# A change to a kernel

A Trainium2 kernel in raw Bass. Each change is traced through the code before it is run; then its result is given, and at the end why.

## The inputs

From the reference program:

~~~python
kernel_name = 'mk_flamingo_gated_d1_seqx_r4_5ca045'
~~~

The reference program's inputs, by name, type and shape:

~~~text
x: float32 [8, 256, 256]
ctx_768: float32 [8, 77, 192]
g_xattn: float32 [1]
g_ffn: float32 [1]
L0_xattn_wq: float32 [256, 256]
L0_xattn_bq: float32 [256]
L0_xattn_wk: float32 [192, 256]
L0_xattn_bk: float32 [256]
L0_xattn_wv: float32 [192, 256]
L0_xattn_bv: float32 [256]
L0_xattn_wo: float32 [256, 256]
L0_xattn_bo: float32 [256]
L0_ffn_gate_w: float32 [2, 256]
L0_ffn_w1: float32 [2, 256, 1024]
L0_ffn_b1: float32 [2, 1024]
L0_ffn_w2: float32 [2, 1024, 256]
L0_ffn_b2: float32 [2, 256]
L0_ffn_sw1: float32 [256, 1024]
L0_ffn_sb1: float32 [1024]
L0_ffn_sw2: float32 [1024, 256]
L0_ffn_sb2: float32 [256]
~~~

## The kernel

This version passes the check below. Parts that the changes do not touch are left out, as marked.

~~~python
from contextlib import ExitStack
import concourse.bass as bass
from concourse import mybir
F32 = mybir.dt.float32
F32R = mybir.dt.float32r
I32 = mybir.dt.int32
U32 = mybir.dt.uint32
ALU = mybir.AluOpType
ACT = mybir.ActivationFunctionType
AX_X = mybir.AxisListType.X
P = 128
BATCHES, SEQ, DIM = 8, 256, 256
KEYS, CROSS = 77, 192
HEADS = 16
HEAD_DIM = DIM // HEADS
HIDDEN = 1024
EXPERTS = 2
# ... lines 18 to 22 left out
TOKENS = BATCHES * SEQ
TILES = TOKENS // P
TB = SEQ // P
KC = DIM // P
GROUPS = KC
HG = HEADS // GROUPS
GK = HG * KEYS
HALF = GK // 2
HH = HG // 2
HR = P // 2
CHUNKS = -(-GK // P)
TURNS = GROUPS * CHUNKS // 2
PAIRS = HG // 2
HP = PAIRS // 2
PK = 2 * KEYS
LEFT = PK - P
ROWS = [P] * PAIRS + [PAIRS * LEFT]
PD = 2 * HEAD_DIM
CK = 96
CKC = CROSS // CK
HC = HIDDEN // P
HB = 4
YH = 4 * KEYS
TP = 4
PTOK = TP * P
RT = 2
RTOK = RT * P
RTILES = TOKENS // RTOK
MOST_ROUNDS = RTILES + 1
ROW = DIM + 1
V_B1 = GROUPS
VECS = V_B1 + (1 + EXPERTS) * HC
NO_TOKEN = 1 << 14
WARM = (10, 5)
# ... lines 57 to 62 stand in the diff
TILE0 = [TB * u[0] for u in UNITS]
TURN2S = [1 if len(u) == 1 else KC for u in UNITS]
TURN2_0 = [sum(TURN2S[:u]) for u in range(len(UNITS) + 1)]
TILES_AS = [sum(UNIT_TILES[u % 2:u:2]) for u in range(len(UNITS) + 2)]
CHUNKS_SHARED = len(UNITS) * HC
LO_ON_POOL = (1, 4, 5)
FOLDED = {2, 4, 11, 12, 16, 19, 25, 29, 30, 31}
SORTED_BANK = 0
PE_ORDER = """
# ... lines 72 to 115 left out
    n2l.3.0.0 ot.1.1 n2l.3.1.1 ad.2 val.7.0 hl.24 x1.7.1 s2.4 wl.5 wl.4 hl.26 hl.27 pl.3.0 hl.30 ch.4 hl.31
    n2l.4.0.1 pl.4.0 seam ad.3 hl.32 hl.34 hl.35 hl.38 xsl.0 hl.39 ad.4
"""
POOL_ORDER = """
    bl.0 bl.1 bl.2 bl.3 klo.0.0 klo.0.1 klo.1.0 klo.1.1 di.0.0 ql.1 rp.0 rp.1 rp.2 di.0.1 rp.3 di.0.2 bc di.0.3
    bi.0 di.1.0 ql.2 di.1.1 bi.1 di.1.2 bi.2 di.1.3 ql.3 bi.3 di.2.0 bi.4 di.2.1 bi.5 ro.0.0 ql.4 ro.0.1 di.2.2
    ro.0.2 di.2.3 ro.0.3 bi.6 di.3.0 bi.7 di.3.1 ql.5 di.3.2 hl.1 di.3.3 hl.4 di.4.0 hl.5 ro.1.0 ro.1.1 ro.1.2
    di.4.1 ro.1.3 di.4.2 ql.6 di.4.3 di.5.0 hl.9 di.5.1 di.5.2 scat.0 hl.12 ql.7 di.5.3 hl.13 di.6.0 ro.2.0
    ro.2.1 di.6.1 ro.2.2 di.6.2 ro.2.3 scat.1 di.6.3 di.7.0 scat.2 hl.17 di.7.1 di.7.2 di.7.3 hl.20 hl.21 ro.3.0
# ... lines 125 to 132 stand in the diff
        step, *at = word.split(".")
        yield step, [int(n) for n in at]
def lo_count(q, on_pool):
    return sum((n % HC in LO_ON_POOL) == on_pool for n in range(q + 1))
LO_DVE = lo_count(CHUNKS_SHARED - 1, False)
LO_POOL = lo_count(CHUNKS_SHARED - 1, True)
def folded_count(quarter):
    return sum(n < quarter for n in FOLDED)
def build(nc, x, ctx_768, g_xattn, g_ffn, wq, bq, wk, bk, wv, bv, wo, bo,
          gate_w, w1, b1, w2, b2, sw1, sb1, sw2, sb2, out):
    k_dram = nc.dram_tensor("k_dram", (P, 2 * GROUPS, BATCHES * KEYS), F32).ap()
    sorted_dram = nc.dram_tensor("sorted_dram", (TOKENS + RTOK, ROW), F32).ap()
    part_dram = nc.dram_tensor("part_dram", (TOKENS, DIM), F32).ap()
    def tiled(rows):
        return rows.rearrange("(t p) d -> p t d", p=P)
    x_rows = tiled(x.rearrange("b s d -> (b s) d"))
    ctx = ExitStack()
    with ctx:
        def sem(name):
            return ctx.enter_context(nc.semaphore(name))
        def sb(name, shape, dt=F32, scope=ctx):
            return scope.enter_context(nc.sbuf_tensor(name, shape, dt))
        x_all = sb("x_all", [P, TILES, DIM])
        xn2 = sb("xn2", [P, 2, TP, ROW])
        x2T = [sb(f"x2T_{n}", [P, KC * PTOK], F32R) for n in ("hi", "lo")]
        h32 = sb("h32", [P, 2, PTOK])
        hT = [sb(f"hT_{n}", [P, HB, PTOK], F32R) for n in ("hi", "lo")]
# ... lines 160 to 168 left out
        gate_rows = sb("gate_rows", [P, EXPERTS, DIM])
        gate_diff = sb("gate_diff", [P, DIM])
        gate_term = sb("gate_term", [P, TP, DIM])
        bias_rows = sb("bias_rows", [P, 2, DIM])
# ... lines 173 to 183 left out
        before = sb("before", [P, P])
# ... lines 185 to 191 left out
        relu_b1 = sb("relu_b1", [P, EXPERTS, HC])
        other_sum = sb("other_sum", [P, EXPERTS, DIM])
# ... lines 194 to 200 left out
        plan = sb("plan", [P, 5])
        plan_int = sb("plan_int", [P, 5], I32)
        half_slot = sb("half_slot", [P, 1])
        half_drop = sb("half_drop", [P, 1])
        place_int = sb("place_int", [P, 2, TP], U32)
        att = ExitStack()
        q_sb = [sb(f"q_{n}", [P, 2, GROUPS, SEQ], F32R, scope=att) for n in ("hi", "lo")]
        k_own = sb("k_own", [P, 2, 2 * GROUPS, HH, KEYS], F32R, scope=att)
# ... lines 209 to 220 stand in the diff
        smax = sb("smax", [P, 2, 4, HG], scope=att)
        rsum = sb("rsum", [P, 2, 4, HG], scope=att)
        rinv = sb("rinv", [P, 2, 4, HG], scope=att)
        att.close()
        ew = sb("ew", [P, EXPERTS, 4, KC * HIDDEN], F32R)
        ew1_sb = [[ew[:, e, n, :].rearrange("p (k h) -> p k h", k=KC) for n in range(2)] for e in range(EXPERTS)]
        ew2_sb = [[ew[:, e, 2 + n, :].rearrange("p (k d) -> p k d", k=HC) for n in range(2)] for e in range(EXPERTS)]
        xs = sb("xs", [P, RT, ROW])
# ... lines 229 to 232 left out
        part = sb("part", [P, RT, DIM])
        final = sb("final", [P, RT, DIM])
        other_row = sb("other_row", [P, EXPERTS, DIM])
        half_b1 = sb("half_b1", [P, HC])
        half_other = sb("half_other", [P, DIM])
        half_token = sb("half_token", [P, 2], U32)
        half_part = sb("half_part", [P, DIM])
        half_final = sb("half_final", [P, DIM])
        wqo_in = stage[:, 0, 0:2 * KC * DIM].rearrange("p (w k d) -> p w k d", w=2, k=KC)
        wk_sb = stage[0:CK + 1, 0, 1024:1536].rearrange("p (k d) -> p k d", k=CKC)
        wv_sb = stage[0:CK + 1, 0, 1536:2048].rearrange("p (k d) -> p k d", k=CKC)
# ... lines 244 to 253 stand in the diff
        y_ps = ctx.enter_context(nc.psum_tensor("y_ps", [P, TP, DIM], F32))
        consts_made = sem("consts_made")
        head_made = sem("head_made")
        before_made = sem("before_made")
        numbers_made = sem("numbers_made")
        empty_made = sem("empty_made")
        cleared = [sem(f"cleared_{n}") for n in ("k", "v")]
        iotas = sem("iotas")
# ... lines 262 to 276 left out
        wqo_hi = sem("wqo_hi")
# ... lines 278 to 280 left out
        rows_ready = sem("rows_ready")
# ... lines 282 to 289 left out
        v_32 = sem("v_32")
        v_in = [sem(f"v_in{n}") for n in range(2)]
# ... lines 292 to 294 left out
        other_step = [sem(f"other_step{n}") for n in range(EXPERTS)]
# ... lines 296 to 316 left out
        o_ps = sem("o_ps")
        o_hi = sem("o_hi")
        o_lo = sem("o_lo")
# ... lines 320 to 380 left out
        def score_heads(quarter):
            return score_banks(quarter)[:, :, 0:HALF].rearrange("p n (h k) -> p n h k", k=KEYS)
        def heads_of(b, k):
            return probs[:, b % 2, k, :].rearrange("p (n q k i) -> p n i q k", n=2, q=2, i=HP)
        def by_head(rows):
            return rows.rearrange("p (n i q) -> p n i q", n=2, q=2)
        def value_bank(j):
            return y_ps[0:KEYS, 2 * (j % 2):2 * (j % 2) + 2, :].rearrange("p t d -> p (t d)")
# ... lines 389 to 393 left out
        def _(sp):
# ... lines 395 to 402 left out
            sp.dma_start(wv_sb[0:CK, :, :], wv.rearrange("(k p) d -> p k d", p=CK)).then_inc(wv_in, 16)
            sp.dma_start(wv_sb[CK:CK + 1, 0, :], bv.rearrange("(o d) -> o d", o=1)).then_inc(wv_in, 16)
# ... lines 405 to 407 left out
            def keys_out(half):
                sp.wait_ge(k_hi, GROUPS * (half + 1))
                sp.wait_ge(k_lo, GROUPS * (half + 1))
                cols = slice(half * YH, (half + 1) * YH)
                sp.dma_start(k_dram[:, :, cols], k_parts[:, :, :, cols].rearrange("p m g n -> p (m g) n")
                             ).then_inc(k_out[half], 16)
            def keys_in(b):
                n = b % 2
                if b <= 2:
                    sp.wait_ge(cleared[0], 1)
                else:
                    sp.wait_ge(s_ready, 4 * (b - 1))
                sp.wait_ge(k_out[b // 4], 16)
                for h in range(HG):
# ... lines 422 to 447 stand in the diff
                    sp.wait_ge(kT_ps, 2 * GROUPS)
                    sp.wait_ge(v_ps, BATCHES // 2)
                elif n == 1:
                    sp.wait_ge(s_ready, 4)
                else:
                    sp.wait_ge(w_hi[n - 2], 1)
                    sp.wait_ge(w_lo[n - 2], 1)
                if n == 5:
# ... lines 456 to 459 left out
            def fill():
                sp.wait_ge(empty_made, 2)
                rows = sorted_dram[TOKENS:TOKENS + RTOK, :].rearrange("(t p) d -> p t d", p=P)
                sp.dma_start(rows, empty_rows[:, :, :]).then_inc(filled, 16)
            part_rows = tiled(part_dram)
            def store_part(u):
                sp.wait_ge(y_out, u + 1)
                tiles = slice(TILE0[u], TILE0[u] + UNIT_TILES[u])
                sp.dma_start(part_rows[:, tiles, :], x_all[:, tiles, :]).then_inc(part_out, 16)
            def load_sorted(tile):
                rows = sorted_dram[bass.ds(tile * RTOK, RTOK), :].rearrange("(t p) d -> p t d", p=P)
                sp.dma_start(xs[:, :, :], rows).then_inc(xs_in, 16)
            for step, at in walk(SP_ORDER):
                if step == "kw":
                    keys_out(*at)
                if step == "kr":
                    keys_in(*at)
                if step == "vr":
                    values_in(*at)
                if step == "wd":
                    weights_in(*at)
                if step == "fl":
                    fill()
                if step == "ps":
                    store_part(*at)
                if step == "xs":
                    sp.wait_ge(proj_ps, BATCHES)
# ... lines 487 to 511 left out
            sp.dma_start(xs[:, 0, :], sorted_dram[bass.ds(shared_half * P, P), :]).then_inc(xs_in, 16)
# ... lines 513 to 518 left out
        def _(pool):
            nc.gpsimd.memset(ident[:, :], 0.0).then_inc(iotas, 1)
            nc.gpsimd.memset(own_head[:, :], 1.0).then_inc(iotas, 1)
            pool.wait_ge(iotas, 2)
            nc.gpsimd.affine_select(out=ident[:, :], in_=ident[:, :], compare_op=ALU.not_equal, fill=1.0, base=0,
                                    pattern=[[-1, P]], channel_multiplier=1).then_inc(consts_made, 1)
            nc.gpsimd.affine_select(out=own_head[:, :], in_=own_head[:, :], compare_op=ALU.is_ge, fill=0.0, base=0,
                                    pattern=[[-HEAD_DIM, HG]], channel_multiplier=1).then_inc(iotas, 1)
            pool.wait_ge(iotas, 3)
# ... lines 528 to 535 stand in the diff
            nc.gpsimd.memset(before[:, :], 1.0).then_inc(iotas, 1)
            nc.gpsimd.memset(zero_tile[:, :], 0.0).then_inc(iotas, 1)
            nc.gpsimd.memset(empty_rows[:, :, :], 0.0).then_inc(iotas, 1)
            nc.gpsimd.iota(seams[:, :], pattern=[[P, TILES]], base=0, channel_multiplier=0,
                           allow_small_or_imprecise_dtypes=True).then_inc(iotas, 1)
            nc.gpsimd.iota(number[:, :], pattern=[[P, TILES]], base=0, channel_multiplier=1,
                           allow_small_or_imprecise_dtypes=True).then_inc(numbers_made, 1)
            nc.gpsimd.iota(flip[:, :], pattern=[[-P, TILES]], base=TOKENS - 1, channel_multiplier=-1,
                           allow_small_or_imprecise_dtypes=True).then_inc(numbers_made, 1)
            pool.wait_ge(iotas, 8)
            nc.gpsimd.affine_select(out=before[:, :], in_=before[:, :], compare_op=ALU.is_gt, fill=0.0, base=0,
# ... lines 547 to 552 stand in the diff
                                   gate_w.rearrange("e d -> (e d)").partition_broadcast(P)).then_inc(gate_in, 16)
                elif n == 3:
                    pool.dma_start(b2_rows, b2.rearrange("e d -> (e d)").partition_broadcast(P)).then_inc(rows_loaded, 16)
                else:
                    pool.dma_start(bias_rows[:, n - 1, :], (bo, sb2)[n - 1].partition_broadcast(P)).then_inc(rows_loaded, 16)
            def scale_biases():
                pool.wait_ge(rows_loaded, 16 * 3)
                pool.wait_ge(gains_ready, 1)
                for n in range(EXPERTS):
                    nc.gpsimd.tensor_tensor(bias_rows[:, 1, :], bias_rows[:, 1, :],
                                            b2_rows[:, n * DIM:(n + 1) * DIM], ALU.add).then_inc(biases, 1)
                    pool.wait_ge(biases, n + 1)
                for n in range(2):
                    nc.gpsimd.tensor_scalar(bias_rows[:, n, :], bias_rows[:, n, :], gains[:, n:n + 1], None,
                                            ALU.mult).then_inc(rows_ready, 1)
            def bias_x(b):
                if b == 0:
                    pool.wait_ge(rows_ready, 2)
# ... lines 571 to 574 left out
            def keys_lo(half, g):
                n = half * GROUPS + g
                pool.wait_ge(k_32, n + 1)
                pool.wait_ge(k_hi, n + 1)
                cols = slice(half * YH, (half + 1) * YH)
                nc.gpsimd.tensor_tensor(k_parts[:, 1, g, cols].bitcast(F32R), k32[:, g, cols], k_parts[:, 0, g, cols],
# ... lines 581 to 585 left out
            def divide(b, k):
                pool.wait_ge(p_rinv, 4 * b + k + 1)
                pq = heads_of(b, k)
                inverse = by_head(rinv[:, b % 2, k, :]).unsqueeze(4).to_broadcast([P, 2, HP, 2, KEYS])
                nc.gpsimd.tensor_tensor(pq, pq, inverse, ALU.mult).then_inc(p_ready, 1)
            def scatter(u):
# ... lines 592 to 597 left out
                nc.gpsimd.tensor_copy(xn2[:, n, 0:tiles, DIM:ROW].rearrange("p t o -> p (t o)"),
# ... lines 599 to 607 left out
            def hidden_lo(q):
                width = UNIT_TILES[q // HC] * P
                pool.wait_ge(h_32, q + 1)
                nc.gpsimd.tensor_tensor(hT[1][:, q % HB, 0:width], h32[:, q % 2, 0:width], hT[0][:, q % HB, 0:width],
                                        ALU.subtract).then_inc(h_lo_pool, 1)
            def weights_lo(n):
                pool.wait_ge(w_hi[n], 1)
                hi, lo = weights(n)
                for piece in range(4):
                    cols = slice(piece * PTOK, (piece + 1) * PTOK)
                    ins = nc.gpsimd.tensor_tensor(lo[:, cols], stage[:, n % 2, cols], hi[:, cols], ALU.subtract)
# ... lines 619 to 635 left out
            def refine1(part):
                if part == 0:
                    pool.wait_ge(seeds1, 3)
                tiles = slice(TB * LN_GROUPS[2][0], TB * (LN_GROUPS[2][-1] + 1))
                refine(mv, rstd, nt, shift, tiles, root1[2], 4 * part, part)
            def refine2(u, part):
                if part == 0:
                    pool.wait_ge(seed2, 3 * (u + 1))
                tiles = slice(TILE0[u], TILE0[u] + UNIT_TILES[u])
# ... lines 645 to 668 left out
            pool.wait_ge(proj_ps, BATCHES)
            nc.gpsimd.memset(part[:, :, :], 0.0).then_inc(part_clear, 1)
            pool.wait_ge(other_scaled, 1)
            nc.gpsimd.tensor_tensor(other_row[:, :, :], other_row[:, :, :],
                                    bias_rows[:, 1, :].unsqueeze(1).to_broadcast([P, EXPERTS, DIM]), ALU.add
# ... lines 674 to 678 left out
            first = pool.value_load(plan_int[0:1, FIRST:FIRST + 1], min_val=1, max_val=RTILES)
# ... lines 680 to 705 left out
            with pool.Fori(0, first) as j:
                routed(j, 0)
            with pool.Fori(first, rounds) as j:
# ... lines 709 to 724 left out
        def _(act):
            act.dma_start(y_sb, ctx_768.rearrange("b s d -> s b d")).then_inc(context_in, 16)
            act.dma_start(wk_sb[CK:CK + 1, 0, :], bk.rearrange("(o d) -> o d", o=1)).then_inc(wk_in, 16)
            act.dma_start(wk_sb[0:CK, :, :], wk.rearrange("(k p) d -> p k d", p=CK)).then_inc(wk_in, 16)
            def context_turned(n):
                act.wait_ge(yT_ps, n + 1)
                nc.scalar.activation(yT[0:CK, n // 2, (n % 2) * YH:(n % 2 + 1) * YH],
                                     (s_ps[0:CK, n, 0:YH] if n < 2 else
                                      y_ps[0:CK, 2 * n - 4:2 * n - 2, :].rearrange("p t d -> p (t d)")[:, 0:YH]),
                                     ACT.Copy).then_inc(yT_sb, 1)
            def vectors():
                act.wait_ge(vecs_ps, 1)
                nc.scalar.activation(bq_sb[:, :], bank[1][:, 0:GROUPS], ACT.Copy, scale=HEAD_DIM ** -0.5)
                nc.scalar.activation(vec_cols[:, :], bank[1][:, 0:VECS], ACT.Copy).then_inc(vecs_rdy, 1)
            def cut_wqo(n):
                act.wait_ge((wq_in, wo_in)[n], 16)
                nc.scalar.activation(wqo_sb[0][:, n, :, :], wqo_in[:, n, :, :], ACT.Copy).then_inc(wqo_hi, 1)
            def key_bank(half, g):
                return (h_ps[:, g, 0:YH] if half == 0 else
                        y_ps[:, 2 * g:2 * g + 2, :].rearrange("p t d -> p (t d)")[:, 0:YH])
            def keys(half, g, rounded):
                act.wait_ge(kT_ps, half * GROUPS + g + 1)
                if half == 0:
                    act.wait_ge(k_diag_rdy, g + 1)
                cols = slice(half * YH, (half + 1) * YH)
                to = k_parts[:, 0, g, cols].bitcast(F32R) if rounded else k32[:, g, cols]
# ... lines 751 to 757 stand in the diff
                if b >= 2:
                    act.wait_ge(xnT_ps, b - 1)
                for t in range(TB):
                    n = b * TB + t
                    ins = nc.scalar.activation(xn[:, b % 2, t, :], x_all[:, n, :], ACT.Identity,
                                               scale=rstd[:, n:n + 1], bias=shift[:, n:n + 1])
                ins.then_inc(xn_ready, 1)
            def inputs(b, m):
# ... lines 766 to 768 left out
                nc.scalar.activation(xnT[0][:, :, :].rearrange("p k s -> p (k s)"), bank[m][:, :], ACT.Copy
                                     ).then_inc(xnT_hi, 1)
            def queries(b, m):
                act.wait_ge(vecs_rdy, 1)
                act.wait_ge(q_ps, b + 1)
                if b == 0:
                    act.wait_ge(yT_ps, 2 * CKC)
                elif b >= 2:
                    act.wait_ge(q_lo, b - 1)
                to = qT if b == 0 else q32
                for g in range(GROUPS):
                    ins = nc.scalar.activation(to[:, g, :], bank[m][:, g * SEQ:(g + 1) * SEQ], ACT.Identity,
                                               bias=bq_sb[:, g:g + 1], scale=HEAD_DIM ** -0.5)
                ins.then_inc(q_32 if b else q_hi, 1)
            def queries_hi(b):
# ... lines 784 to 786 left out
                nc.scalar.activation(q_sb[0][:, b % 2, :, :], q32[:, :, :], ACT.Copy).then_inc(q_hi, 1)
            def exponents(b, k):
                quarter = 4 * b + k
                to = probs[:, b % 2, k, :]
                if quarter not in FOLDED:
                    act.wait_ge(s_shifted, quarter + 1 - folded_count(quarter))
                    nc.scalar.activation(to, to, ACT.Exp).then_inc(p_exp, 1)
# ... lines 794 to 800 left out
                for h in range(HG):
                    keys = slice(h % HH * KEYS, (h % HH + 1) * KEYS)
# ... lines 803 to 806 left out
            def turned(b, u, m):
                act.wait_ge(pT_ps, TURNS * b + u + 1)
                if b >= 1 and u == 0:
                    act.wait_ge(o_ps, b)
                nc.scalar.activation(pT[:, 2 * u:2 * u + 2, :].rearrange("p c s -> p (c s)"), bank[m][:, :], ACT.Copy
                                     ).then_inc(pT_sb, 1)
            def attended(b, m):
                act.wait_ge(o_ps, b + 1)
                if b >= 1:
                    act.wait_ge(proj_ps, b)
                nc.scalar.activation(oT[0][:, :, :].rearrange("p g s -> p (g s)"), bank[m][:, :], ACT.Copy
                                     ).then_inc(o_hi, 1)
            def normalise2(u):
# ... lines 820 to 825 left out
                for t in range(UNIT_TILES[u]):
                    n = TILE0[u] + t
                    ins = nc.scalar.activation(xn2[:, u % 2, t, 0:DIM], x_all[:, n, :], ACT.Identity,
                                               scale=rstd2[:, n:n + 1], bias=shift2[:, n:n + 1])
                ins.then_inc(xn2_ready, 1)
            def turned2(u, kc, m):
                act.wait_ge(x2T_ps, TURN2_0[u] + kc + 1)
                act.wait_ge(h_in_ps, HC * u)
                nc.scalar.activation(x2T[0][:, kc * PTOK:(kc + 1) * PTOK], bank[m][:, :], ACT.Copy).then_inc(x2T_hi, 1)
# ... lines 835 to 840 stand in the diff
                    act.wait_ge(y_used, q - HB + 1)
                nc.scalar.activation(hT[0][:, q % HB, 0:width], h_ps[:, q % 2, 0:width], ACT.Relu,
                                     bias=b1_sb[:, 0, c:c + 1]).then_inc(h_hi, 1)
                if q >= 2:
                    on_pool = (q - 2) % HC in LO_ON_POOL
                    act.wait_ge(h_lo_pool if on_pool else h_lo, lo_count(q - 2, on_pool))
                nc.scalar.activation(h32[:, q % 2, 0:width], h_ps[:, q % 2, 0:width], ACT.Relu,
                                     bias=b1_sb[:, 0, c:c + 1]).then_inc(h_32, 1)
            def weights_hi(n):
# ... lines 850 to 857 stand in the diff
            def sorted_hi(j, m):
                act.wait_ge(proj_ps, BATCHES)
                act.wait_ge(xsT_ps, j + 1)
                nc.scalar.activation(xsT[0][:, bass.ds(j % 2, 1), :, :].rearrange("p o k s -> p (o k s)"),
                                     bank[m][:, :], ACT.Copy).then_inc(xsT_hi, 1)
            def others(m):
                act.wait_ge(other_ps, 1)
                act.wait_ge(proj_ps, BATCHES)
                nc.scalar.activation(other_row[:, :, :].rearrange("p e d -> p (e d)"), bank[m][:, :], ACT.Copy,
# ... lines 867 to 913 left out
            first = act.value_load(plan_int[0:1, FIRST:FIRST + 1], min_val=1, max_val=RTILES)
            rounds = act.value_load(plan_int[0:1, ROUNDS:ROUNDS + 1], min_val=RTILES, max_val=MOST_ROUNDS)
            def hidden(j, c, e):
# ... lines 917 to 922 left out
                nc.scalar.activation(h32[:, c % 2, 0:RTOK], hidden_bank(c % 4)[:, 0:RTOK], ACT.Relu,
# ... lines 924 to 929 left out
            with act.Fori(0, first) as j:
                routed(j, 0)
            with act.Fori(first, rounds) as j:
                routed(j, 1)
            act.wait_ge(half_in, 16 * 2)
            for c in range(HC):
# ... lines 936 to 940 left out
                nc.scalar.activation(hT[0][:, c % HB, 0:P], h32[:, c % 2, 0:P],
# ... lines 942 to 944 left out
                nc.scalar.activation(h32[:, c % 2, P:2 * P], h32[:, c % 2, 0:P], ACT.Relu, bias=half_b1[:, c:c + 1]
                                     ).then_inc(half_32, 1)
        @block.vector
        def _(dve):
# ... lines 949 to 960 left out
            def group_tiles(n):
                return slice(TB * LN_GROUPS[n][0], TB * (LN_GROUPS[n][-1] + 1))
            def unit_tiles(u):
                return slice(TILE0[u], TILE0[u] + UNIT_TILES[u])
# ... lines 965 to 998 left out
            def seed1():
                dve.wait_ge(var_ready, BATCHES)
# ... lines 1001 to 1008 left out
            def keys_diagonal(g):
                dve.wait_ge(head_made, 1)
                dve.wait_ge(kT_ps, g + 1)
                nc.vector.tensor_tensor(k_diag[:, g, :, :], h_ps[:, g, 0:KEYS].unsqueeze(1).to_broadcast([P, HG, KEYS]),
                                        own_head[:, :].unsqueeze(2).to_broadcast([P, HG, KEYS]), ALU.mult
                                        ).then_inc(k_diag_rdy, 1)
            def gate_difference():
                dve.wait_ge(gate_in, 16)
                nc.vector.tensor_tensor(gate_diff[:, :], gate_rows[:, 1, :], gate_rows[:, 0, :], ALU.subtract
                                        ).then_inc(gate_cut, 1)
            def cut_bias():
                dve.wait_ge(vecs_rdy, 1)
                nc.vector.tensor_scalar(relu_b1[:, :, :], b1_sb[:, 1:1 + EXPERTS, :], 0.0, None, ALU.max
                                        ).then_inc(rb_cut, 1)
            def other_sums(e, part):
                n = 3 + 2 * e
# ... lines 1025 to 1030 stand in the diff
                        nc.vector.tensor_scalar(other_sum[:, e, :], w2_in[:, c, :], scale, None, ALU.mult
                                                ).then_inc(other_step[e], 1)
                        continue
                    dve.wait_ge(other_step[e], c)
                    nc.vector.scalar_tensor_tensor(out=other_sum[:, e, :], in0=w2_in[:, c, :], scalar=scale,
                                                   in1=other_sum[:, e, :], op0=ALU.mult, op1=ALU.add
                                                   ).then_inc(other_step[e], 1)
            def inputs_lo(b, m):
                dve.wait_ge(xnT_hi, b + 1)
                nc.vector.tensor_tensor(xnT[1][:, :, :].rearrange("p k s -> p (k s)"), bank[m][:, :],
# ... lines 1041 to 1046 left out
            def shifted(b, k):
# ... lines 1048 to 1053 left out
                m = by_head(smax[:, b % 2, k, :]).unsqueeze(4).to_broadcast([P, 2, HP, 2, KEYS])
# ... lines 1055 to 1062 left out
            def attended_lo(b, m):
                dve.wait_ge(o_hi, b + 1)
                nc.vector.tensor_tensor(oT[1][:, :, :].rearrange("p g s -> p (g s)"), bank[m][:, :],
                                        oT[0][:, :, :].rearrange("p g s -> p (g s)"), ALU.subtract).then_inc(o_lo, 1)
            def add_attention(b, m):
# ... lines 1068 to 1070 left out
                rows = x_all[:, b * TB:(b + 1) * TB, :].rearrange("p t d -> p (t d)")
                nc.vector.scalar_tensor_tensor(out=rows, in0=bank[m][:, :], scalar=gains[:, 0:1], in1=rows,
                                               op0=ALU.mult, op1=ALU.add).then_inc(x1_ready, 1)
                dve.wait_ge(x1_ready, b + 1)
                for t in range(b * TB, (b + 1) * TB):
                    ins = nc.vector.bn_stats(stats2[:, t, :], x_all[:, t, :])
                ins.then_inc(stats2_rdy, 1)
            def turned2_lo(u, kc, m):
                dve.wait_ge(x2T_hi, TURN2_0[u] + kc + 1)
                cols = slice(kc * PTOK, (kc + 1) * PTOK)
                nc.vector.tensor_tensor(x2T[1][:, cols], bank[m][:, :], x2T[0][:, cols], ALU.subtract
# ... lines 1082 to 1087 stand in the diff
                    ins = nc.vector.scalar_tensor_tensor(
                        out=gate_term[:, t, :], in0=xn2[:, u % 2, t, 0:DIM], scalar=1.0, in1=gate_diff[:, :], op0=ALU.mult,
                        op1=ALU.mult, accum_out=gate_sb[:, t:t + 1])
                ins.then_inc(gate_rdy, 1)
                dve.wait_ge(gate_rdy, u + 1)
                dve.wait_ge(numbers_made, 2)
                dve.wait_ge(counts_ps, u)
                nc.vector.tensor_scalar(chosen[:, 0:tiles], gate_sb[:, 0:tiles], 0.0, None, ALU.is_gt
                                        ).then_inc(chosen_rdy, 1)
# ... lines 1097 to 1102 left out
            def place(u, m):
# ... lines 1104 to 1111 left out
                nc.vector.tensor_tensor_scan(running[:, 1:tiles + 1], bank[m][:, 128:128 + tiles], zero_tile[:, 0:tiles],
                                             running[:, 0:1], ALU.add, ALU.add).then_inc(rank_step, 1)
                dve.wait_ge(rank_step, 5 * u + 4)
                nc.vector.tensor_tensor(rank1[:, 0:tiles], bank[m][:, 64:64 + tiles], running[:, 0:tiles], ALU.add
# ... lines 1116 to 1153 left out
            def shared_lo(q):
                width = UNIT_TILES[q // HC] * P
                dve.wait_ge(h_32, q + 1)
                nc.vector.tensor_tensor(hT[1][:, q % HB, 0:width], h32[:, q % 2, 0:width], hT[0][:, q % HB, 0:width],
                                        ALU.subtract).then_inc(h_lo, 1)
            def add_shared(u):
                dve.wait_ge(y_used, HC * (u + 1))
                dve.wait_ge(xn2_ready, u + 1)
                for t in range(0, UNIT_TILES[u], TB):
                    rows = x_all[:, TILE0[u] + t:TILE0[u] + t + TB, :].rearrange("p t d -> p (t d)")
                    ins = nc.vector.scalar_tensor_tensor(
                        out=rows, in0=y_ps[:, t:t + TB, :].rearrange("p t d -> p (t d)"), scalar=gains[:, 1:2],
                        in1=rows, op0=ALU.mult, op1=ALU.add)
# ... lines 1167 to 1171 left out
            def sorted_lo(j, m):
                dve.wait_ge(xsT_hi, j + 1)
                nc.vector.tensor_tensor(xsT[1][:, bass.ds(j % 2, 1), :, :].rearrange("p o k s -> p (o k s)"),
                                        bank[m][:, :],
                                        xsT[0][:, bass.ds(j % 2, 1), :, :].rearrange("p o k s -> p (o k s)"),
                                        ALU.subtract).then_inc(xsT_lo, 1)
            nc.vector.memset(yT[CK:CK + 1, 0, :], 1.0).then_inc(ones_row, 1)
            nc.vector.memset(k_own[:, :, :, :, :].rearrange("p n c h k -> p (n c h k)").bitcast(F32), 0.0
                             ).then_inc(cleared[0], 1)
# ... lines 1181 to 1231 left out
            first = dve.value_load(plan_int[0:1, FIRST:FIRST + 1], min_val=1, max_val=RTILES)
            rounds = dve.value_load(plan_int[0:1, ROUNDS:ROUNDS + 1], min_val=RTILES, max_val=MOST_ROUNDS)
            def routed(j, e):
                q = CHUNKS_SHARED + j * HC
                for c in range(HC):
                    dve.wait_ge(h_32, q + c + 1)
                    nc.vector.tensor_tensor(hT[1][:, c % HB, 0:RTOK], h32[:, c % 2, 0:RTOK], hT[0][:, c % HB, 0:RTOK],
                                            ALU.subtract).then_inc(h_lo, 1)
                    if c == 0:
                        dve.wait_ge(xs_in, 16 * (j + 1))
                        dve.wait_ge(gathered, 32 * j)
                        nc.vector.tensor_copy(gather_token[:, :], xs[:, :, DIM:ROW].rearrange("p t o -> p (t o)")
# ... lines 1244 to 1258 left out
            with dve.Fori(0, first) as j:
                routed(j, 0)
            with dve.Fori(first, rounds) as j:
                routed(j, 1)
            def half_hidden(c):
# ... lines 1264 to 1268 left out
                nc.vector.tensor_reduce(out=h32[:, c % 2, 0:P],
                                        in_=hidden_bank(c % 4)[:, 0:2 * P].rearrange("p (m s) -> p s m", m=2),
                                        axis=AX_X, op=ALU.add).then_inc(half_sum, 1)
            def half_hidden_lo(c):
                dve.wait_ge(half_32, c + 1)
                nc.vector.tensor_tensor(hT[1][:, c % HB, 0:P], h32[:, c % 2, P:2 * P], hT[0][:, c % HB, 0:P],
# ... lines 1275 to 1277 left out
            nc.vector.tensor_copy(half_token[:, 0:1], xs[:, 0, DIM:ROW]).then_inc(half_ids, 1)
            dve.wait_ge(seam_step, SEAM_OPS + 4)
            nc.vector.tensor_tensor(half_token[:, 1:2], xs[:, 0, DIM:ROW], half_drop[:, :], ALU.add).then_inc(half_ids, 1)
# ... lines 1281 to 1290 left out
        def _(pe):
            def mm(out_, lhsT, rhs, start, stop, **kw):
                return nc.tensor.matmul(out_, lhsT, rhs, start=start, stop=stop, **kw)
            def cut(out_, lhs, rhs, start, stop, **kw):
                for n, (a, b) in enumerate(((0, 0), (1, 0), (0, 1))):
                    ins = mm(out_, lhs(a), rhs(b), start and n == 0, stop and n == 2, **kw)
# ... lines 1297 to 1302 left out
            def context_turn(n):
# ... lines 1304 to 1306 left out
                to = s_ps[0:CK, n, :] if n < 2 else y_ps[0:CK, 2 * n - 4:2 * n - 2, :].rearrange("p t d -> p (t d)")
                for q in range(4):
                    ins = nc.tensor.transpose(to[:, q * KEYS:(q + 1) * KEYS],
                                              y_sb[:, (n % 2) * 4 + q, (n // 2) * CK:(n // 2 + 1) * CK],
                                              ident[0:KEYS, 0:KEYS])
                ins.then_inc(yT_ps, 1)
            def vectors():
                pe.wait_ge(consts_made, 1)
                pe.wait_ge(vecs_in, 16 * 3)
                nc.tensor.transpose(bank[1][:, 0:VECS], vec_rows[:, :], ident[0:VECS, 0:VECS]).then_inc(vecs_ps, 1)
            def keys(half, g):
                pe.wait_ge(wk_in, 32)
                pe.wait_ge(ones_row, 1)
                pe.wait_ge(yT_sb, 3 + half)
                to = (h_ps[:, g, 0:YH] if half == 0 else
                      y_ps[:, 2 * g:2 * g + 2, :].rearrange("p t d -> p (t d)")[:, 0:YH])
                if half == 1:
                    pe.wait_ge(yT_sb, 4)
                for k in range(CKC):
                    rows = slice(0, CK + 1 if k == 0 else CK)
                    ins = mm(to, wk_sb[rows, k, g * P:(g + 1) * P], yT[rows, k, half * YH:(half + 1) * YH], k == 0,
                             k == CKC - 1)
                ins.then_inc(kT_ps, 1)
            def values_in(j):
                pe.wait_ge(wv_in, 32)
                pe.wait_ge(yT_sb, 4)
                if j < 2:
                    pe.wait_ge(k_32, GROUPS + j + 1)
                    pe.wait_ge(k_hi, GROUPS + j + 1)
                else:
                    pe.wait_ge(v_32, j - 1)
                for n in range(2):
                    for k in range(CKC):
                        b, rows = 2 * j + n, slice(0, CK + 1 if k == 0 else CK)
                        ins = mm(value_bank(j)[:, n * DIM:(n + 1) * DIM], yT[rows, k, b * KEYS:(b + 1) * KEYS],
                                 wv_sb[rows, k, :].rearrange("p (g m d) -> p m g d", g=GROUPS, m=2), k == 0,
                                 k == CKC - 1)
                ins.then_inc(v_ps, 1)
            def inputs(b, m):
# ... lines 1346 to 1348 left out
                for kc in range(KC):
                    for t in range(TB):
                        ins = nc.tensor.transpose(bank[m][:, kc * SEQ + t * P:kc * SEQ + (t + 1) * P],
                                                  xn[:, b % 2, t, kc * P:(kc + 1) * P], ident[:, :])
                ins.then_inc(xnT_ps, 1)
            def queries(b, m):
# ... lines 1355 to 1357 left out
                for g in range(GROUPS):
                    for kc in range(KC):
                        ins = cut(bank[m][:, g * SEQ:(g + 1) * SEQ],
# ... lines 1361 to 1368 left out
            def scores(b, k):
# ... lines 1370 to 1381 left out
                if b == 0:
                    pe.wait_ge(k_diag_rdy, g + 1)
                    for half in range(2):
                        ins = mm(s_to[:, half, 0:HALF], qT[:, g, t * P:(t + 1) * P],
                                 k_diag[:, g, half * HH:(half + 1) * HH, :].rearrange("p h k -> p (h k)"), True, True)
                else:
# ... lines 1388 to 1390 left out
                    tokens = slice(t * P, (t + 1) * P)
                    for n, (qm, km) in enumerate(((0, 0), (1, 0), (0, 1))):
                        for half in range(2):
                            rows = slice(half * HR, (half + 1) * HR)
                            ins = mm(s_to[:, half, 0:HALF], q_sb[qm][rows, b % 2, g, tokens],
                                     k_own[rows, b % 2, km * GROUPS + g, :, :].rearrange("p h k -> p (h k)"), n == 0, n == 2)
                ins.then_inc(s_ready, 1)
            def turn(b, u, m):
                fill_bank(m, pT_sb, TURNS * b + u + 1)
                pe.wait_ge(p_ready, 4 * b + (2 if u < CHUNKS // 2 else 4))
                for v in range(2):
                    g, c = divmod(2 * u + v, CHUNKS)
                    for t in range(TB):
                        if c < PAIRS:
                            first = c // HP * (GK // 2 + HP * LEFT) + c % HP
                            cols = slice(first, first + HP * (P - 1) + 1, HP)
                        else:
                            cols = slice(HP * P, HP * P + ROWS[c])
                        ins = nc.tensor.transpose(bank[m][0:ROWS[c], v * SEQ + t * P:v * SEQ + (t + 1) * P],
                                                  probs[:, b % 2, g * TB + t, cols], ident[:, :])
# ... lines 1411 to 1425 stand in the diff
                fill_bank(m, x1_ready, b + 1)
                pe.wait_ge(wqo_lo, 2)
                pe.wait_ge(o_lo, b + 1)
                for t in range(TB):
                    for kc in range(KC):
                        ins = cut(bank[m][:, t * DIM:(t + 1) * DIM], lambda n: oT[n][:, kc, t * P:(t + 1) * P],
                                  lambda n: wqo_sb[n][:, 1, kc, :], kc == 0, kc == KC - 1)
                ins.then_inc(proj_ps, 1)
            def turn2(u, kc, m):
                fill_bank(m, x2T_lo, TURN2_0[u] + kc + 1)
                pe.wait_ge(xn2_ready, u + 1)
                for n in range(TP):
                    t, k = (n, kc) if TURN2S[u] == KC else (n % TB, n // TB)
                    ins = nc.tensor.transpose(bank[m][:, n * P:(n + 1) * P], xn2[:, u % 2, t, k * P:(k + 1) * P],
# ... lines 1440 to 1444 left out
            def count(u, m):
# ... lines 1446 to 1449 left out
                mm(bank[m][:, 64:64 + tiles], before[:, :], chosen[:, 0:tiles], True, True)
                mm(bank[m][:, 128:128 + tiles], ones[:, :], chosen[:, 0:tiles], True, True).then_inc(counts_ps, 1)
# ... lines 1452 to 1465 left out
            def shared_y(u, c):
# ... lines 1467 to 1469 left out
                if c == 0:
                    pe.wait_ge(w_lo[1], 1)
                    if u == 0:
                        pe.wait_ge(k_32, 2 * GROUPS)
                        pe.wait_ge(k_hi, 2 * GROUPS)
                        pe.wait_ge(v_32, BATCHES // 2)
# ... lines 1476 to 1482 left out
            def other(m):
                fill_bank(m, other_scaled, 1)
                pe.wait_ge(iotas, 8)
                for e in range(EXPERTS):
                    pe.wait_ge(other_step[e], HC)
                    ins = mm(bank[m][:, e * DIM:(e + 1) * DIM], ones[:, :], other_sum[:, e, :], True, True)
                ins.then_inc(other_ps, 1)
            def sorted_turn(j, m):
                pe.wait_ge(xs_in, 16 * (j + 1))
                for kc in range(KC):
                    for t in range(RT):
                        ins = nc.tensor.transpose(bank[m][:, kc * RTOK + t * P:kc * RTOK + (t + 1) * P],
                                                  xs[:, t, kc * P:(kc + 1) * P], ident[:, :])
                ins.then_inc(xsT_ps, 1)
            def warm(n):
                pe.wait_ge(consts_made, 1)
                for _ in range(WARM[n]):
                    mm((s_ps[:, 1, 0:P], bank[0][:, 0:P])[n], ident[:, :], ident[:, :], True, True)
            for step, at in walk(PE_ORDER):
# ... lines 1502 to 1509 left out
                if step == "vp":
                    values_in(*at)
# ... lines 1512 to 1533 left out
                if step == "xst":
                    fill_bank(at[0], xsT_lo, 1)
                    pe.wait_ge(seam_rdy, 1)
                    first = pe.value_load(plan_int[0:1, FIRST:FIRST + 1], min_val=1, max_val=RTILES)
# ... lines 1538 to 1568 left out
            with pe.Fori(0, first) as j:
                routed(j, 0)
            with pe.Fori(first, rounds) as j:
# ... lines 1572 to 1574 left out
            for n in range(HC + 3):
                if n < HC:
# ... lines 1577 to 1580 left out
                    for kc in range(KC):
                        both = xsT_parts[:, :, bass.ds(rounds % 2, 1), kc, 0:P].rearrange("p m o s -> p m (o s)")
                        for m in range(2):
                            ins = mm(hidden_bank(n % 4)[:, 0:2 * P], sw1_sb[m][:, kc, n * P:(n + 1) * P], both,
# ... lines 1585 to 1597 left out
def kernel(**inputs):
# ... lines 1599 to 1607 left out
    out = nc.dram_tensor("out", (TOKENS, DIM), F32, kind="ExternalOutput").ap()
    build(nc, *args, out)
    r = run_bass_kernel_spmd(nc, [arrays], core_ids=[0])
    return r.results[0]["out"].reshape(BATCHES, SEQ, DIM)
~~~

## The check

Each version is built for the chip and then run in the instruction-level simulator with its race detector on. The run must end, and the outputs must be finite and agree with the reference within bounds. A version can fail by a data race, a semaphore race, a deadlock, NaN or inf, wrong values, a read of memory that it has not written, or a refusal by the build. The simulator fills memory that was never written with NaN and refuses most reads of bytes that still belong to an earlier tile. The race detector takes semaphore waits and drains, with what follows from them, as order. Queue order serves between TensorE's matmuls and transposes, except in the row-tile case below; on another engine it does not order a compute instruction's write after an earlier compute instruction's read, whatever the distance. It also counts as data races, when nothing orders them, two engines on one PSUM bank and 32-partition quadrant, reads included; two matmuls from different row tiles of one tiling mode into one bank and quadrant; and two Pool instructions in which different Q7 cores both read or both write the same 16 partitions, the cores being counted from each operand's start partition. A wait on an engine's compute instruction covers its earlier compute instructions. Most reads of SBUF or PSUM bytes last written under another tensor's name are refused, padding included.

## Change 1, to the kernel above

~~~diff
--- before.py
+++ after.py
@@ -57,6 +57,7 @@
 FIRST, ROUNDS, AGAIN, SHARED_HALF, HALF_EXPERT = range(5)
 SEAM_OPS = 7
 VALUE_LOADS = 4 + PAIRS
+VALUE_BATCHES = BATCHES // 2
 UNITS = [[0], [1, 2], [3, 4], [5, 6], [7]]
 LN_GROUPS = [[0], [1], [2, 3, 4, 5, 6, 7]]
 UNIT_TILES = [TB * len(u) for u in UNITS]
@@ -125,8 +126,7 @@
     ro.3.1 ro.3.2 ro.3.3 hl.25 ro.4.0 ro.4.1 hl.28 ro.4.2 hl.29 ro.4.3 scat.3 scat.4 hl.33 hl.36 hl.37
 """
 SP_ORDER = """
-    fl.0 kw.0 kw.1 kr.1 kr.2 wd.0 vr.0 vr.1 wd.1 kr.3 vr.2 kr.4 wd.3 vr.3 kr.5 vr.4 wd.2 vr.5 kr.6 ps.0 kr.7
-    vr.6 vr.7 ps.1 wd.4 wd.5 ps.2 ps.3 xs ps.4
+    fl.0 kw.0 kw.1 kr.1 kr.2 wd.0 wd.1 vr.0 kr.3 vr.1 kr.4 wd.3 kr.5 wd.2 kr.6 ps.0 kr.7 ps.1 wd.4 wd.5 ps.2 ps.3 xs ps.4
 """
 def walk(order):
     for word in order.split():
@@ -209,12 +209,10 @@
         q32 = sb("q32", [P, GROUPS, SEQ], scope=att)
         xnT = [sb(f"xnT_{n}", [P, KC, SEQ], F32R, scope=att) for n in ("hi", "lo")]
         xn = sb("xn", [P, 2, TB, DIM], scope=att)
-        v32 = sb("v32", [KEYS, BATCHES // 2, 2, 2, GROUPS * HR], scope=att)
         vec_rows = sb("vec_rows", [VECS, P], scope=att)
         wqo_sb = [sb(f"wqo_{n}", [P, 2, KC, DIM], F32R, scope=att) for n in ("hi", "lo")]
-        v_pair = sb("v_pair", [P, 2, 2, GROUPS * HP, PD], scope=att)
-        v_left = sb("v_left", [P, 2, GROUPS, P], scope=att)
-        yT = sb("yT", [CK + 1, CKC, BATCHES * KEYS], scope=att)
+        v_pair = sb("v_pair", [P, 2, BATCHES, GROUPS * HP, PD], scope=att)
+        v_left = sb("v_left", [P, BATCHES, GROUPS, P], scope=att)
         probs = sb("probs", [P, 2, 4, GK], scope=att)
         pT = sb("pT", [P, GROUPS * CHUNKS, SEQ], scope=att)
         oT = [sb(f"oT_{n}", [P, GROUPS, SEQ], F32R, scope=att) for n in ("hi", "lo")]
@@ -244,10 +242,14 @@
         y_sb = stage[0:KEYS, 1, 0:BATCHES * CROSS].rearrange("p (b d) -> p b d", b=BATCHES)
         k_diag = stage[:, 1, 0:GROUPS * GK].rearrange("p (g h k) -> p g h k", g=GROUPS, h=HG)
         qT = stage[:, 1, GROUPS * GK:GROUPS * GK + GROUPS * SEQ].rearrange("p (g s) -> p g s", g=GROUPS)
+        v32 = [held[0:KEYS, :, :].rearrange("k a c -> k (a c)").rearrange("k (m b d) -> k m b d", m=2, b=VALUE_BATCHES)
+               for held in (gate_term, h32)]
+        yT = pT[0:CK + 1, :, :].rearrange("p c s -> p (c s)")[:, 0:CKC * BATCHES * KEYS].rearrange(
+            "p (k n) -> p k n", k=CKC)
         k32 = xn2[:, :, :, :].rearrange("p a t r -> p (a t r)")[:, 0:GROUPS * GK].rearrange(
             "p (g n) -> p g n", g=GROUPS)
         k_parts = probs[:, 1, :, :].rearrange("p q n -> p (q n)").rearrange("p (m g n) -> p m g n", m=2, g=GROUPS)
-        b2_rows = h32[:, 0, 0:EXPERTS * DIM]
+        b2_rows = other_sum[:, :, :].rearrange("p e d -> p (e d)")
         s_ps = ctx.enter_context(nc.psum_tensor("s_ps", [P, 2, 512], F32))
         bank = [ctx.enter_context(nc.psum_tensor(f"bank{n}", [P, 512], F32)) for n in range(2)]
         h_ps = ctx.enter_context(nc.psum_tensor("h_ps", [P, 2, 512], F32))
@@ -422,26 +424,25 @@
                     rows = slice(h * HEAD_DIM, (h + 1) * HEAD_DIM)
                     sp.dma_start(k_own[rows, n, :, h % HH, :].bitcast(F32), k_dram[rows, :, b * KEYS:(b + 1) * KEYS]
                                  ).then_inc(k_in[n], 16)
-            def values_in(b):
-                n = b % 2
-                sp.wait_ge(cleared[1], 2)
-                sp.wait_ge(v_32, b // 2 + 1)
-                if b >= 2:
-                    sp.wait_ge(o_ps, b - 1)
+            def values_in(share):
+                batches = slice(share * VALUE_BATCHES, (share + 1) * VALUE_BATCHES)
+                sp.wait_ge(cleared[1], 3 * (share + 1))
+                sp.wait_ge(v_32, (share + 1) * VALUE_BATCHES // 2)
                 split = P - KEYS
                 for half, parity, to, key in ((0, 0, 0, 0), (0, 1, KEYS, 0), (1, 0, 0, LEFT), (1, 1, split, 0)):
                     rows = KEYS if half == parity else split
-                    heads = v32[key:key + rows, b // 2, n, half, :].rearrange("k (c q f) -> k c q f", q=2, f=HEAD_DIM)
+                    heads = v32[share][key:key + rows, half, :, :].rearrange("k b (c q f) -> k (b c) q f", q=2, f=HEAD_DIM)
                     cols = slice(parity * HEAD_DIM, (parity + 1) * HEAD_DIM)
-                    sp.dma_start(v_pair[to:to + rows, n, half, :, cols], heads[:, :, parity, :]).then_inc(v_in[n], 16)
+                    sp.dma_start(v_pair[to:to + rows, half, batches, :, cols].rearrange("p b c f -> p (b c) f"),
+                                 heads[:, :, parity, :]).then_inc(v_in[share], 16)
                 for half in range(2):
                     key = split if half == 0 else 0
-                    left = v32[key:key + LEFT, b // 2, n, half, :].rearrange("k (g d) -> k g d", g=GROUPS)
+                    left = v32[share][key:key + LEFT, half, :, :].rearrange("k b (g d) -> k (b g) d", g=GROUPS)
                     for i in range(HP):
                         first = (2 * i + 1 - half) * HEAD_DIM
                         rows = slice(half * HP * LEFT + i, (half + 1) * HP * LEFT, HP)
-                        sp.dma_start(v_left[rows, n, :, half * HR + first:half * HR + first + HEAD_DIM],
-                                     left[:, :, first:first + HEAD_DIM]).then_inc(v_in[n], 16)
+                        sp.dma_start(v_left[rows, batches, :, half * HR + first:half * HR + first + HEAD_DIM].rearrange(
+                                     "p b g f -> p (b g) f"), left[:, :, first:first + HEAD_DIM]).then_inc(v_in[share], 16)
             def weights_in(n):
                 if n == 0:
                     sp.wait_ge(wqo_lo, 2)
@@ -528,8 +529,11 @@
             nc.gpsimd.affine_select(out=own_head[:, :], in_=own_head[:, :], compare_op=ALU.is_ge, fill=0.0,
                                     base=HEAD_DIM - 1, pattern=[[HEAD_DIM, HG]], channel_multiplier=-1
                                     ).then_inc(head_made, 1)
-            nc.gpsimd.memset(v_pair[:, :, :, :, :], 0.0).then_inc(cleared[1], 1)
-            nc.gpsimd.memset(v_left[:, :, :, :], 0.0).then_inc(cleared[1], 1)
+            def clear_values(share):
+                batches = slice(share * VALUE_BATCHES, (share + 1) * VALUE_BATCHES)
+                for half in range(2):
+                    nc.gpsimd.memset(v_pair[:, half, batches, :, :], 0.0).then_inc(cleared[1], 1)
+                nc.gpsimd.memset(v_left[:, batches, :, :], 0.0).then_inc(cleared[1], 1)
             for n, gain in enumerate((g_xattn, g_ffn)):
                 pool.dma_start(gains[:, n:n + 1], gain.partition_broadcast(P)).then_inc(small_in, 16)
             nc.gpsimd.memset(ones[:, :], 1.0).then_inc(iotas, 1)
@@ -547,6 +551,8 @@
                                     pattern=[[1, P]], channel_multiplier=-1).then_inc(before_made, 1)
             nc.gpsimd.iota(empty_rows[:, :, DIM:ROW].rearrange("p t o -> p (t o)"), pattern=[[P, RT]], base=NO_TOKEN,
                            channel_multiplier=1, allow_small_or_imprecise_dtypes=True).then_inc(empty_made, 2)
+            for share in range(2):
+                clear_values(share)
             def rows_in(n):
                 if n == 0:
                     pool.dma_start(gate_rows[:, :, :].rearrange("p e d -> p (e d)"),
@@ -751,7 +757,9 @@
                 nc.scalar.activation(to, key_bank(half, g), ACT.Copy).then_inc(k_hi if rounded else k_32, 1)
             def value_rows(j):
                 act.wait_ge(v_ps, j + 1)
-                nc.scalar.activation(v32[:, j, :, :, :].rearrange("k n m d -> k (n m d)"), value_bank(j), ACT.Copy
+                at = 2 * j % VALUE_BATCHES
+                nc.scalar.activation(v32[2 * j // VALUE_BATCHES][:, :, at:at + 2, :].rearrange("k m n d -> k n m d"),
+                                     value_bank(j).rearrange("k (n m d) -> k n m d", n=2, m=2), ACT.Copy
                                      ).then_inc(v_32, 1)
             def normalise(b):
                 act.wait_ge(root1[min(b, 2)], ROOT_OPS if b < 2 else POOL_ROOT)
@@ -835,6 +843,7 @@
             def shared_hidden(q):
                 if q == 0:
                     act.wait_ge(rows_ready, 2)
+                    act.wait_ge(v_in[1], 16 * VALUE_LOADS)
                 width, c = UNIT_TILES[q // HC] * P, q % HC
                 act.wait_ge(h_in_ps, q + 1)
                 if q >= HB:
@@ -850,8 +859,8 @@
                 act.wait_ge(w_in[n], 16)
                 if n in (2, 3):
                     act.wait_ge(s_ready, 4 * BATCHES)
-                    for half in range(2):
-                        act.wait_ge(v_in[half], 16 * VALUE_LOADS * BATCHES // 2)
+                    for share in range(2):
+                        act.wait_ge(v_in[share], 16 * VALUE_LOADS)
                 if n >= 4:
                     act.wait_ge(proj_ps, BATCHES)
                 nc.scalar.activation(weights(n)[0], stage[:, n % 2, :], ACT.Copy).then_inc(w_hi[n], 1)
@@ -1025,6 +1034,7 @@
                 w2_in = stage[:, n % 2, :].rearrange("p (c d) -> p c d", c=HC)
                 dve.wait_ge(w_in[n], 16)
                 dve.wait_ge(rb_cut, 1)
+                dve.wait_ge(rows_ready, 2)
                 for c in range(part * HB, (part + 1) * HB):
                     scale = relu_b1[:, e, c:c + 1]
                     if c == 0:
@@ -1082,6 +1092,8 @@
                                         ).then_inc(x2T_lo, 1)
             def choose(u):
                 tiles, own = UNIT_TILES[u], unit_tiles(u)
+                if u == 0:
+                    dve.wait_ge(v_in[0], 16 * VALUE_LOADS)
                 dve.wait_ge(gate_cut, 1)
                 dve.wait_ge(xn2_ready, u + 1)
                 for t in range(tiles):
@@ -1411,15 +1423,15 @@
                 ins.then_inc(pT_ps, 1)
             def attend(b, m):
                 fill_bank(m, o_lo, b + 1)
-                pe.wait_ge(v_in[b % 2], 16 * VALUE_LOADS * (b // 2 + 1))
+                pe.wait_ge(v_in[b // VALUE_BATCHES], 16 * VALUE_LOADS)
                 pe.wait_ge(pT_sb, TURNS * (b + 1))
                 for g in range(GROUPS):
                     for i in range(PAIRS):
                         cols = slice(i * PD, (i + 1) * PD)
-                        mm(bank[m][cols, g * SEQ:(g + 1) * SEQ], v_pair[:, b % 2, i // HP, g * HP + i % HP, :],
+                        mm(bank[m][cols, g * SEQ:(g + 1) * SEQ], v_pair[:, i // HP, b, g * HP + i % HP, :],
                            pT[:, g * CHUNKS + i, :], g == 0, False, skip_group_check=True)
                 for g in range(GROUPS):
-                    ins = mm(bank[m][:, g * SEQ:(g + 1) * SEQ], v_left[0:ROWS[PAIRS], b % 2, g, :],
+                    ins = mm(bank[m][:, g * SEQ:(g + 1) * SEQ], v_left[0:ROWS[PAIRS], b, g, :],
                              pT[0:ROWS[PAIRS], g * CHUNKS + PAIRS, :], False, True, skip_group_check=True)
                 ins.then_inc(o_ps, 1)
             def project(b, m):
~~~

### Trace

1. Hunks in diff order.
- VALUE_BATCHES = 4 is added.
- SP_ORDER now has vr.0 and vr.1 only, after wd.1 and after kr.3.
- The tensors v32 and yT are removed. v_pair becomes [P,2,8,4,32] with half first and batch second, and v_left becomes [P,8,2,128].
- v32 becomes two views, gate_term for batches 0 to 3 and h32 for 4 to 7. yT becomes a view of pT, and b2_rows moves from h32 to other_sum.
- values_in(share) waits cleared[1] and v_32, then issues DMAs onto v_in[share].
- Pool memsets move into clear_values, after the iota of empty_rows, three increments per share.
- value_rows writes a 4-D view of v32.
- shared_hidden(0) waits v_in[1]; weights_hi waits 16*VALUE_LOADS on each v_in.
- other_sums waits rows_ready 2, and choose(0) waits v_in[0].
- attend indexes v_in, v_pair and v_left by batch.

2. Space. Per partition, yT gave back 2*616*4 = 4928 bytes and v32 8192 bytes. v_pair grows from 2048 to 8192 bytes, and v_left the same. Net: -13120 + 12288 = -832 bytes. The allocation shrinks.

3. View sizes. gate_term is 4*256 = 1024 words, h32 is 2*512 = 1024 words, and m=2, b=4 leaves d=128 = GROUPS*HR (2*64). pT has 10*256 = 2560 words, and yT needs 1232 of them on 97 partitions. k_diag and qT are untouched. All three fit, and each name is the tensor's own for both writer and reader.

4. DMA counts. In values_in, the first loop issues 4 DMAs and the second 2*HP = 4, so 8 = VALUE_LOADS (4 + PAIRS). Each share therefore brings v_in[share] to 128, which is exactly what attend waits for. For b=0 and b=3 that is v_in[0]; for b=4 and b=7 it is v_in[1]. No two shares mix on one semaphore, and every wait asks for the full total.

5. DMA merges. For v_pair, "p b c f -> p (b c) f": b steps 4*32 = 128 and c steps 32 with count 4, so they merge. For v_left, b steps 256, g steps 128 with count 2, so they merge. The source "k b (c q f) -> k (b c) q f" has c stepping 32 four times inside b's 128, and "(b g)" has g stepping 64 twice inside 128. Both sides name 16 (b c) entries or 8 (b g) entries. Legal, and batch-major on both sides.

6. Clearing. Pool memsets increment cleared[1] in order: 1, 2, 3 for share 0 and 4, 5, 6 for share 1. `sp.wait_ge(cleared[1], 3 * (share + 1))` covers exactly the share's memsets. v_32 reaches 2 after value_rows(1) and 4 after value_rows(3), and `(share + 1) * VALUE_BATCHES // 2` gives 2 and 4. That holds.

7. Is v32 overwritten while the DMAs read it? gate_term's next printed writer is choose, and `dve.wait_ge(v_in[0], 16 * VALUE_LOADS)` stands before it. h32's next printed writer is shared_hidden(0), and `act.wait_ge(v_in[1], 16 * VALUE_LOADS)` stands before it. Full counts mean the DMAs have finished, as "DMA: Bandwidth & Descriptors" in the Trainium skill says of a completion semaphore.

8. b2_rows in other_sum. Pool reads it in two adds, waits `biases, n + 1` after each, and only then increments rows_ready. DVE waits rows_ready 2 before the first write of other_sum, for both experts. Could that block? w_in[3] comes after kr.4, which waits s_ready 12. That needs probs[0] reused for batch 2, so batch 0's divides must be done; di.0.3 stands after bc in POOL_ORDER. No cycle appears.

9. yT in pT. turned(0,0) writes pT after pT_ps 1, a PE increment. That covers values_in(3)'s reads of yT if vp.3 precedes the first turn in PE_ORDER. Those lines are left out, so this stays unproved. wd.0 waits v_ps 4 and stands before vr.0, so v_ps 4 does precede attend(0).

10. value_rows. What does the bank hold? PE writes `value_bank(j)[:, n * DIM:(n + 1) * DIM]` from wv viewed as "p m g d", with b = 2*j + n. The bank is thus ordered (n, m, d), n the batch and m the half. The input view "k (n m d) -> k n m d" has shape [77, n=2, m=2, 128]. The output is `[:, :, at:at + 2, :]` of v32, whose axes are k, m, b, d, and `.rearrange("k m n d -> k m n d")` changes nothing. It is [77, m=2, n=2, 128]. Both shapes read [77,2,2,128], so no shape test separates them.

11. By hand for j=0, at=0. Output axis 1 is the half and axis 2 the batch; input axis 1 is the batch and axis 2 the half.
- out[0][0] = batch 0 half 0, right.
- out[half 0][batch 1] = in[batch 0][half 1], wrong.
- out[half 1][batch 0] = in[batch 1][half 0], wrong.
- out[1][1] = batch 1 half 1, right.
For j=1, at = 2 and for j=3, at = 6 % 4 = 2 the same swap occurs inside the share's second pair.

12. Does a reader undo it? values_in takes `v32[share][key:key + rows, half, :, :]` with half on axis 1 and b as batch, and puts it at `v_pair[..., half, batches, ...]`. attend reads `v_pair[:, i // HP, b, ...]` as half, batch. None swaps back. Batch 0's half-1 heads use batch 1's half-0 values, and batch 1's half-0 heads use batch 0's half-1 values. All elements are initialised and finite.

13. Weighing. The swap in value_rows is certain on every schedule and corrupts half the attention values of every batch; it then reaches x_all and out through project. The only open point, vp.3 against the first turn, rests on unseen lines. The rest closes by counts and waits. Forecast: the run will end, with finite outputs far from the reference.

Verdict before the run: it gives wrong values (chance of passing: 3 in 100).

### Result

The version failed with a data race.

~~~text
RaceCondition: Single-core race (core 0)
READ(wqo_hi) without proper synchronization with prior op WRITE(ew) which is DVE instruction #303, but this READ is only synchronized with DVE instructions through #302.
Prior Instruction I-2404 : DVE TensorTensor wait:S[w_hi3]>=1 out=[dt.float32r@ew_set+6144:[[16384, 128], [1, 2048]]] in=[dt.float32@stage_set+2048:[[4096, 128], [1, 2048]], dt.float32r@ew_set+4096:[[16384, 128], [1, 2048]]] op=AluOpType.subtract  update:S[w_lo3]++1
Current Instruction I-4112 :  PE Matmult wait:S[o_lo]>=7 out=[dt.float32@bank1_set:[[512, 128], [1, 256]]] in=[dt.float32r@wqo_hi_set+512:[[1024, 128], [1, 256]], dt.float32r@oT_hi_set:[[512, 128], [1, 128]]] start_tensor_calc=True stop_tensor_calc=False tile_size=(128, 128) tile_position=(0, 0) 
~~~

## Trying a fix

PE's project(6), waiting `o_lo` 7, reads `wqo_hi+512` unordered after DVE's #303, the low half of weights(3) at `ew+6144`, 2048 words. `ew` reuses the space of `att`. In words from its start, `q_sb`, `k_own`, `q32`, `xnT` and `xn` end at 2048, 4512, 5024, 6048 and 7072. Formerly `v32` reached 9120; removing its line puts `vec_rows` at 7072 and `wqo_hi` at 7200 to 8224. The read takes 7712 to 7968, inside DVE's 6144 to 8192. weights_hi(3) waits only `s_ready` 32 and both `v_in`, while wo serves until project(7). Trace step 2 counted the total, not placement. Everything below 8192 must be dead by `s_ready` 32. The two wq halves are, so putting both first moves wo to 8224; a wait on `proj_ps` could stall weights that earlier work needs.

~~~diff
--- before.py
+++ after.py
@@ -211,5 +211,6 @@
         xn = sb("xn", [P, 2, TB, DIM], scope=att)
         vec_rows = sb("vec_rows", [VECS, P], scope=att)
-        wqo_sb = [sb(f"wqo_{n}", [P, 2, KC, DIM], F32R, scope=att) for n in ("hi", "lo")]
+        wqo_cut = sb("wqo_cut", [P, 2, 2, KC, DIM], F32R, scope=att)
+        wqo_sb = [wqo_cut[:, :, n, :, :] for n in range(2)]
         v_pair = sb("v_pair", [P, 2, BATCHES, GROUPS * HP, PD], scope=att)
         v_left = sb("v_left", [P, BATCHES, GROUPS, P], scope=att)
~~~

The new tensor holds wq high and low at 7200 to 8224, then wo to 9248; total space is unchanged. Queries of batch 7 read wq before its scores raise `s_ready` to 32, so weights(3) meets only finished data. Expert 1 waits `proj_ps` 8. `value_rows` permutes its output to "k n m d", so the swap in trace steps 10 and 11 is absent. Left-out uses of `wqo_sb` likely index views equally well; later unseen overlays remain the risk. Chance of passing: 86 in 100.

The patched version passed the check.

The run confirms that moving wo clears the race and that the left-out uses of `wqo_sb` accept the views; it does not test the feared stall on `proj_ps`, and no chip ran it. The patch cures the fault and gives up nothing. A `proj_ps` wait before weight 3 is written was not run. "waits only `s_ready` 32 and both `v_in`" is false: `act.wait_ge(w_in[n], 16)` stands first, though it does not order the last projections.

## Why change 1 failed

When tensors share space, one's last use of the shared bytes must be ordered before the other's first write of them; the Trainium skill's overview gives the rule for two engines, and the missing order comes from the message. Before the change no wait supplied it for `project`: `v32` alone kept `wqo_sb` beyond expert 0's half of `ew`, and `if n >= 4:` guards the rest. A chip could project with overwritten weights (not run).

The trace in hindsight. Step 2 stopped at "The allocation shrinks". It assumed that freeing space is harmless and never asked what moves. The printed `att.close()`, followed by `ew = sb("ew", ...)`, shows the overlay, and the guard `if n >= 4:` shows that expert 0's half needs everything `project` reads to lie beyond its 32768 bytes.

The swap that steps 10 to 12 conclude is false; their account of the bank's order and of the readers' axes holds. Step 10 misreads the destination view: the code has `.rearrange("k m n d -> k n m d")`, which exchanges the two axes, so it matches the bank's `"k (n m d) -> k n m d"`. By hand for j=0, the source's batch 0, half 1 lands in half 1, batch 0. No swap exists, and the patched version keeps these lines. Step 13 therefore called a fault certain that is absent. Its "The rest closes by counts and waits" is false too, since no wait orders the write of weight 3 after the last projections.

To carry over. When a change removes or resizes a tensor in a scope whose space is later reused, recompute the offset of every tensor allocated after it, and check each one that now overlaps the reusing tensor against the waits before that tensor's writes.
